# A change to a kernel

A Trainium2 kernel in raw Bass. Each change is traced through the code before it is run; then its result is given, and at the end why.

## The inputs

From the reference program:

~~~python
kernel_name = 'mk_metaformer_d2_conv_nchw128_r4_c515b0'
~~~

The reference program's inputs, by name, type and shape:

~~~text
x: float32 [4, 32, 28, 28]
L0_conv_w_shift1: float32 [32, 32, 1, 1]
L0_conv_w_add1: float32 [32, 32, 1, 1]
L0_conv_bn1_gamma: float32 [32]
L0_conv_bn1_beta: float32 [32]
L0_conv_bn1_mean: float32 [32]
L0_conv_bn1_var: float32 [32]
L0_conv_w_shift2: float32 [32, 32, 3, 3]
L0_conv_w_add2: float32 [32, 32, 3, 3]
L0_conv_bn2_gamma: float32 [32]
L0_conv_bn2_beta: float32 [32]
L0_conv_bn2_mean: float32 [32]
L0_conv_bn2_var: float32 [32]
L0_ffn_ffn_w1: float32 [33, 19, 32, 128]
L0_ffn_ffn_b1: float32 [33, 19, 128]
L0_ffn_ffn_w2: float32 [33, 19, 128, 32]
L0_ffn_ffn_b2: float32 [33, 19, 32]
L0_ffn_wq: float32 [33, 19, 32, 32]
L0_ffn_wk: float32 [33, 19, 32, 32]
L0_ffn_wv: float32 [33, 19, 32, 32]
L0_ffn_wo: float32 [33, 19, 32, 32]
L0_ffn_attn_mask: bool [33, 19]
L0_ffn_ffn_mask: bool [33, 19]
L1_conv_w1: float32 [32, 32, 3, 3]
L1_conv_b1: float32 [32]
L1_conv_w2: float32 [32, 32, 3, 3]
L1_conv_b2: float32 [32]
L1_conv_s_in: float32 [1]
L1_conv_s_a1: float32 [1]
L1_conv_s_a2: float32 [1]
L1_ffn_sigma: float32 [16]
L1_ffn_phi: float32 [1024, 16]
L1_ffn_M_u: float32 [4, 3, 32, 32]
L1_ffn_M_phi_plus: float32 [4, 16, 32, 32]
L1_ffn_M_phi_minus: float32 [4, 16, 32, 32]
L1_ffn_log_weights: float32 [4]
L1_ffn_gumbel: float32 [4]
~~~

## The kernel

This version passes the check below. Parts that the changes do not touch are left out, as marked.

~~~python
from contextlib import ExitStack, contextmanager
import concourse.bass as bass
from concourse import mybir
F32 = mybir.dt.float32
BF16 = mybir.dt.bfloat16
I32 = mybir.dt.int32
U32 = mybir.dt.uint32
U8 = mybir.dt.uint8
ALU = mybir.AluOpType
ACT = mybir.ActivationFunctionType
AX = mybir.AxisListType
ds = bass.ds
P = 128
NIMG, C, SIDE = 4, 32, 28
T = SIDE * SIDE
QU = T // 4
HT = T // 2
HROWS = SIDE // 2
PS_ = SIDE + 2
PADF = 904
NB, NOPS, HID = 33, 19, 128
STEPS = (3, 4, 3)
WARM = dict(inputs=6, means=4, deviations=4, choice=8, weights=8, exponentials=2, sums=2, copies=10)
OPW = 1024
QT, NQ = 112, 7
NK = 16
NPH = T // 2
QC, Q0 = (4 * QT, 3 * QT), (0, 4 * QT)
PR = 4
ADDS = (5, 4)
ADDED = (0, 5, 9)
LE, LO = NPH + 127, NPH + 128
MAGIC = 12582912.0
SCALE = float(C) ** -0.5
SEGS = [(0, 49, 3), (49, 98, 2), (98, 196, 1), (196, 392, 0)]
PC = dict(g=0, be=2, mu=4, va=6, cb=8, sc=10, lw=13, gu=17, sg=21, n=25)
# ... lines 37 to 43 left out
def on_scalar(c8, cg=0):
    return c8 in (1, 4, 6)
RG = 5
CQ = 8
NG = CQ + 9 * CQ
ON_ACT = [on_scalar(g % CQ) for g in range(NG)]
ACT_UPTO = [sum(ON_ACT[:g]) for g in range(NG + 1)]
DVE_UPTO = [g - a for g, a in enumerate(ACT_UPTO)]
# ... lines 52 to 65 left out
def build(nc, x, par, con, ws1, wa1c, wa1r, ws2, wa2c, wa2r, amt, fmt, fwa, fwb, aw,
          cw1, cw2, phe, pho, mpp, mpm, mu, out):
    with ExitStack() as ctx:
        def sb(name, shape, dt=F32):
            return ctx.enter_context(nc.sbuf_tensor(name, shape, dt))
        def sem(name):
            return ctx.enter_context(nc.semaphore(name))
        PS = ctx.enter_context(nc.psum_tensor("PS", [P, 8, 512], F32))
        X = sb("X", [P, T]); XN = sb("XN", [P, T])
        TMP = sb("TMP", [P, NIMG * PS_ * PS_])
        XC, SQ, SD, RS = (TMP[:, n * T:n * T + T] for n in range(4))
        SDC = sb("SDC", [P, QU]); RSC = sb("RSC", [P, QU]); Y1 = sb("Y1", [P, T])
# ... lines 78 to 81 left out
        RING = pool_[:, 0:RG * NIMG * T].rearrange("p (n b t) -> p n b t", n=RG, b=NIMG)
        arena = pool_[:, 0:2 * NQ * T]
        HO = pool_[:, 2 * NQ * T:].rearrange("p (k t) -> p k t", k=NK)
        HIDT = arena[:, 0:4 * T].rearrange("p (n t) -> p n t", n=8)
        UEV = arena[:, 0:4 * T].rearrange("p (n t) -> p n t", n=8)
        HE = sb("HE", [P, NK, NPH])
        QZ = sb("QZ", [P, 4, T])
        Y1R = QZ
        PAR = sb("PAR", [P, PC["n"]]); CON = sb("CON", [P, CC["n"]])
        WS1 = sb("WS1", [P, P]); DMK = sb("DMK", [P, 1]); CORRN = sb("CORRN", [P, C])
        WA1 = sb("WA1", [P, CQ]); WA1R = sb("WA1R", [P, C])
        WS2 = sb("WS2", [P, 9, P]); WA2 = sb("WA2", [P, 9 * CQ]); WA2R = sb("WA2R", [P, 9 * C])
        BN = sb("BN", [P, 24])
        AMT = sb("AMT", [P, NOPS * NB], U8); FMT = sb("FMT", [P, NOPS * NB], U8)
        AMF = HSUM[:, 0:NOPS * NB]; KEYT = sb("KEYT", [P, NOPS * NB])
        LOOK = sb("LOOK", [P, NOPS * NB]); NEXT = sb("NEXT", [P, NOPS]); CAND = sb("CAND", [P, NOPS]); MX8 = sb("MX8", [P, 8])
        KMAX = sb("KMAX", [P, 1]); PREV = sb("PREV", [P, 1])
        KINT = sb("KINT", [P, 1], I32); PINT = sb("PINT", [P, 1], I32)
# ... lines 100 to 103 left out
        VT = sb("VT", [P, NIMG, NQ * C])
        TOPS = sb("TOPS", [P, 2 * NQ, NIMG]); REST = sb("REST", [P, NQ, NIMG])
        MB = sb("MB", [P, NQ, P], BF16); MROW = sb("MROW", [P, T], BF16)
        IDB = sb("IDB", [P, QT], BF16); MINUS = sb("MINUS", [P, QT], BF16)
        XS9 = Y1
        UT = WS2[:, 0:8, :]
        KEYS = Y1; QT_ = QZ[:, 0, :]
        NUM = RS; DEN = SD
        PT = arena[:, 0:PR * NIMG * QC[0]].rearrange("p (n b t) -> p n b t", n=PR, b=NIMG)
        ACC = arena[:, PR * NIMG * QC[0]:(PR + 1) * NIMG * QC[0]].rearrange("p (b t) -> p b t", b=NIMG)
        CW1 = sb("CW1", [P, 9 * P]); CW2 = sb("CW2", [P, 9 * P])
        CQ1 = sb("CQ1", [P, 9 * P], BF16); CQ2 = sb("CQ2", [P, 9 * P], BF16)
        XQP = H1P[:, 0:PADF // 2].bitcast(BF16); HQP = H1P[:, PADF // 2:PADF].bitcast(BF16)
        WS1N = CQ2[:, 0:2 * C].bitcast(F32)
        WS2N = CQ1[:, 0:9 * 2 * C].bitcast(F32).rearrange("p (k m) -> p k m", k=9)
        NMG = sb("NMG", [P, 1])
        WMX = sb("WMX", [P, 2]); WRW = sb("WRW", [P, 2]); QS = sb("QS", [P, 24])
        MPP = sb("MPP", [P, 4, P]); MPM = sb("MPM", [P, 4, P]); MSC = sb("MSC", [P, 4, P])
        ASEG = sb("ASEG", [P, 2, 4, P]); MUR = sb("MUR", [P, 4, 96]); MUS = sb("MUS", [P, 4, 96])
        MUB = sb("MUB", [P, 12, P]); WSM = sb("WSM", [P, 48]); WIX = sb("WIX", [P, 8], U32)
        UPZ = CW1[:, 0:2 + 1024]
        URV = CW2[:, 0:1024]
        def con_(name, w=None, rows=P):
            a = CC[name]
            return CON[0:rows, a:a + (w or P)]
        def par_(name, i=0, w=1):
            return PAR[:, PC[name] + i:PC[name] + i + w]
        def half(ap, h):
            return ap[:, h * HT:(h + 1) * HT]
        def quarter(ap, q):
            return ap[:, q * QU:(q + 1) * QU]
        def rows(ap, h, dh=0, dw=0):
            v = ap[:, 0:PS_ * PS_].rearrange("p (a b) -> p a b", a=PS_)
            return v[:, h * HROWS + dh:h * HROWS + dh + HROWS, dw:dw + SIDE]
        def bank(b, w=HT, rows_=slice(0, P)):
            return PS[rows_, b, 0:w]
        def window(tap):
            v = Y2R.rearrange("p b (r c) -> p b r c", r=PS_)
            return v[:, :, tap // 3:tap // 3 + SIDE, tap % 3:tap % 3 + SIDE]
        def inner(b0, h, n=2):
            v = Y2R.rearrange("p b (r c) -> p b r c", r=PS_)
            return v[:, b0:b0 + n, 1 + h * HROWS:1 + h * HROWS + HROWS, 1:1 + SIDE]
        def grid(ap):
            return ap.rearrange("p (a b) -> p a b", b=SIDE)
        SEL = {True: con_("sel1", 256).rearrange("p (c m) -> p c m", c=CQ),
               False: con_("sel2", 256).rearrange("p (c m) -> p c m", c=CQ)}
        def by_image(src, n, c0=0, w=None):
            return [(slice(32 * b, 32 * b + 32), bass.AP(src.tensor, c0 + 8 * n * b, [[32 * n, 4], [n, 8], [1, w or n]])) for b in range(NIMG)]
        s = {n: sem(n) for n in (
            "sp_woke idle_src corr_in ws_rep x_low_in x_in par_in con_in wa1_in w_a_in sum_in mask_in ws2_in cw_in strip_in mst_in "
            "ln_mean ln_cent ln_sq ln_var ln_sd ln_rs ln_bc ln_out con_mean con_head "
            "bn_sd bn_ready bn_chain pads zeroed c1_done y1_ready ring_free dve_unit act_unit adder_done "
            "h1_ready c2_done y2_ready s2_done s2_ready xs9_ready xs9_chain h2_ready x1_tmp x1_ready "
            "key_chain key_ready row_done decided "
            "ffn_wa ffn_wb att_w ffn_h1 hid_act hid_dve ffn_out ffn_h bias_kept att_proj keys_done q_done v_proj v_done "
            "sc_done st_done top_step top_split top_rows row_act row_dve exp_done acc_done den_done pv_done num_out den_out att_scaled att_wo att_h "
            "wmx_part wmx_rows wmx_row wmx_bc q_sc q_chain cq_chain cq_done x2_ready q_xin cc_done cv_relu cv_q x3_ready "
            "wexp w_fill w_soft u_mixed w_chain sg_ready d_chain d_ready ar_done ut_done ut_ready urv_ready u_done uev_act uev_dve mix_done y_ready stored"
        ).split()}
        ctx.enter_context(nc.allow_non_contiguous_dma("weights' rows are short"))
        block = ctx.enter_context(nc.Block())
        @block.sync
        def _(sp):
            sp.dma_start(half(X, 0), half(x, 0)).then_inc(s["x_in"], 16)
            for q, rows_ in by_image(par, PC["n"], 0, PC["cb"]):
                sp.dma_start(PAR[q, 0:PC["cb"]], rows_).then_inc(s["par_in"], 16)
            sp.dma_start(PAR[:, PC["cb"]:], par[:, PC["cb"]:]).then_inc(s["par_in"], 16)
# ... lines 171 to 192 left out
            def fetch():
                sp.load(raw, KINT[0:1, 0:1], bass_reorder=False)
                sp.reg_mov(code, sp.snap(raw) & (OPW - 1))
                c = sp.snap(code, min_val=0, max_val=4 * NB + 7)
                op = NOPS - (sp.snap(raw, min_val=0, max_val=(NOPS + 1) * OPW - 1) >> OPW.bit_length() - 1)
                sp.reg_mov(which, (NB - (c >> 2)) * NOPS + op)
                w = sp.snap(which, min_val=0, max_val=NB * NOPS - 1)
                with sp.If((c & 1) > 0):
                    sp.dma_start(W4R[:, :, :].rearrange("p i m -> p (i m)"),
                                 aw[ds(w, 1), :, :].broadcast_to([NIMG, C, 4 * C])).then_inc(s["att_w"], 16)
                    sp.nop()
                with sp.If((c & 2) > 0):
                    sp.dma_start(W1R[:, :],
                                 fwa[ds(w, 1), :, :].broadcast_to([NIMG, C, HID + 1])).then_inc(s["ffn_wa"], 16)
                    sp.dma_start(W2S[:, :], fwb[ds(w, 1), :, :].rearrange("a h d -> (a h) d")).then_inc(s["ffn_wb"], 16)
                    sp.nop()
            sp.wait_ge(s["decided"], 1)
            fetch()
            sp.reg_mov(chosen, 1)
            with active_steps(sp, code):
                n = sp.snap(chosen, min_val=1, max_val=NB)
                sp.wait_ge(s["decided"], n + 1)
                sp.sem_inc(s["sp_woke"], 1)
                sp.reg_add(chosen, chosen, 1)
                fetch()
            sp.wait_ge(s["y_ready"], 2)
            sp.dma_start(out, Y1[:, :]).then_inc(s["stored"], 16)
            sp.wait_ge(s["stored"], 16)
        @block.gpsimd
        def _(g):
            hd = CC["head"]
            g.dma_start(CON[:, 0:QU], con[:, 0:QU]).then_inc(s["con_mean"], 16)
            g.dma_start(CON[:, QU:hd], con[:, QU:hd]).then_inc(s["con_head"], 16)
            g.dma_start(CON[:, hd:], con[:, hd:]).then_inc(s["con_in"], 16)
            g.memset(H1P[:, :], 0.0).then_inc(s["pads"], 1)
# ... lines 228 to 239 left out
            g.dma_start(CW2[:, :], cw2).then_inc(s["cw_in"], 16)
            g.wait_ge(s["ws2_in"], 256)
            for tap in range(9):
                g.tensor_copy(WS2[:, tap, :].rearrange("p (n m) -> p n m", n=4),
                              WS2N[:, tap, :].unsqueeze(1).to_broadcast([P, 4, C])).then_inc(s["ws_rep"], 1)
            g.memset(MB[:, :, :], 0.0).then_inc(s["zeroed"], 1)
            g.memset(B2C[:, :], 0.0).then_inc(s["ffn_h"], 1)
            g.memset(MINUS[:, :], -1.0).then_inc(s["zeroed"], 1)
            g.tensor_copy(IDB[:, :], con_("ident", QT)).then_inc(s["zeroed"], 1)
            g.memset(MUB[:, :, :], 0.0).then_inc(s["zeroed"], 1)
            g.wait_ge(s["ln_out"], 2)
            edge = Y2R.rearrange("p b (r c) -> p b r c", r=PS_)
            for e in (edge[:, :, 0, :], edge[:, :, PS_ - 1, :], edge[:, :, 1:1 + SIDE, 0], edge[:, :, 1:1 + SIDE, PS_ - 1]):
                g.memset(e, 0.0).then_inc(s["pads"], 1)
            g.wait_ge(s["adder_done"], 2)
            g.memset(H1P[:, :], 0.0).then_inc(s["pads"], 1)
            g.wait_ge(s["cq_done"], 2)
            g.memset(UPZ, 0.0).then_inc(s["zeroed"], 1)
            g.memset(URV, 0.0).then_inc(s["zeroed"], 1)
        @block.scalar
        def _(a):
            def norm(k, eps):
                for h in range(2):
                    a.wait_ge(s["ln_cent"], 2 * k + h + 1)
                    a.activation(half(SQ, h), half(XC, h), ACT.Square).then_inc(s["ln_sq"], 1)
                a.wait_ge(s["ln_var"], k + 1)
                a.activation(SDC[:, :], bank(2, QU), ACT.Sqrt, bias=con_(eps, 1)).then_inc(s["ln_sd"], 1)
            a.dma_start(half(X, 1), half(x, 1)).then_inc(s["x_low_in"], 16)
            a.wait_ge(s["con_head"], 16)
            a.activation(WSM[:, 44:45], con_("eps6", 1), ACT.Sqrt)
            norm(0, "eps6")
            a.wait_ge(s["par_in"], 80)
            a.activation(BN[:, 0:2], par_("va", 0, 2), ACT.Sqrt, bias=con_("eps5", 1)).then_inc(s["bn_sd"], 1)
            a.activation(WSM[:, 36:40], par_("sg", 0, 4), ACT.Sqrt).then_inc(s["sg_ready"], 1)
            a.wait_ge(s["sg_ready"], 1)
            a.activation(WSM[:, 40:44], WSM[:, 36:40], ACT.Sqrt).then_inc(s["sg_ready"], 1)
            a.wait_ge(s["w_chain"], 2)
            a.activation(WSM[:, 8:12], WSM[:, 4:8], ACT.Exp, accum_out=WSM[:, 12:13]).then_inc(s["wexp"], 1)
            a.activation(WSM[:, 44:45], con_("eps6", 1), ACT.Sqrt)
            for h in range(2):
                a.wait_ge(s["c1_done"], h + 1)
                a.activation(Y1R[:, 0:2, h * HT:h * HT + HT], PS[:, 4 - 4 * h:6 - 4 * h, 0:HT], ACT.Copy).then_inc(s["y1_ready"], 1)
            a.wait_ge(s["y1_ready"], 4)
            a.wait_ge(s["wa1_in"], 32)
# ... lines 284 to 297 left out
            for c in range(2):
                a.activation(inner(0, 0, 4)[64 * c:64 * c + 64], PS[0:64, 0:4, 0:HT].rearrange("p b (r c) -> p b r c", r=HROWS),
                             ACT.Copy).then_inc(s["y2_ready"], 1)
            a.wait_ge(s["y2_ready"], 4)
            a.wait_ge(s["w_a_in"], 64)
            for n in range(9 * CQ):
                g = CQ + n
                if n == CQ:
                    for h in range(2):
                        a.wait_ge(s["s2_done"], h + 1)
                        a.activation(rows(S2P, h, 1, 1), grid(bank(4 + h)), ACT.Copy).then_inc(s["s2_ready"], 1)
                if n in (52, 55):
                    a.wait_ge(s["u_mixed"], 4)
                    a.wait_ge(s["zeroed"], 4)
                    for b in ((n - 52) // 3 * 2, (n - 52) // 3 * 2 + 1):
                        q = slice(32 * b, 32 * b + 32)
                        a.activation(MUB[q, :, q], MUS[q, :, :].rearrange("p i (l e) -> p (i l) e", e=C), ACT.Copy).then_inc(s["d_ready"], 1)
                if n in (63, 66):
                    i = (n - 63) // 3
                    a.wait_ge(s["cq_chain"], 2 * i + 2)
                    a.activation((CQ1, CQ2)[i][:, :], (CW1, CW2)[i][:, :], ACT.Identity, bias=NMG[:, 0:1]).then_inc(s["cq_done"], 1)
                if ON_ACT[g]:
                    a.wait_ge(s["ring_free"], g - RG + 1)
                    a.activation(RING[:, g % RG, :, :].rearrange("p b (r c) -> p b r c", r=SIDE), window(n // CQ), ACT.Abs,
                                 bias=WA2[:, n:n + 1], scale=-1.0).then_inc(s["act_unit"], 1)
            a.wait_ge(s["adder_done"], 2)
# ... lines 324 to 327 left out
            code = a.alloc_register("a_code"); na = a.alloc_register("a_na"); nf = a.alloc_register("a_nf")
            a.load(code, KINT[0:1, 0:1], bass_reorder=False)
            a.reg_mov(code, a.snap(code) & (OPW - 1))
            a.reg_mov(na, 0); a.reg_mov(nf, 0)
            chosen = a.alloc_register("a_chosen")
            a.reg_mov(chosen, 1)
            with active_steps(a, code) as c:
                with a.If((c & 1) > 0):
                    k = a.snap(na, min_val=0, max_val=NB)
                    for h in range(2):
                        a.wait_ge(s["att_proj"], k * 4 + (2 * h + 1))
                        a.activation(half(QT_, h), bank(h), ACT.Copy).then_inc(s["q_done"], 1)
                    a.activation(WSM[:, 44:45], con_("eps6", 1), ACT.Exp)
                    a.wait_ge(s["v_proj"], k + 1)
                    a.activation(VT[0:QT, :, :], PS[0:QT, 4:8, 0:C * NQ], ACT.Copy).then_inc(s["v_done"], 1)
                    a.wait_ge(s["top_rows"], k * 2 + 1)
                    a.activation(MROW[:, 0:QC[0]], bank(6, QC[0]), ACT.Copy).then_inc(s["row_act"], 1)
                    def sums_out(ch):
                        a.wait_ge(s["pv_done"], k * 14 + (NQ * ch + NQ))
                        a.activation(NUM[:, Q0[ch]:Q0[ch] + QC[ch]], bank(6, QC[ch]), ACT.Copy).then_inc(s["num_out"], 1)
                    for st in range(2 * NQ):
                        ch = st // NQ
# ... lines 350 to 362 left out
                    a.wait_ge(s["att_wo"], k * 2 + 1)
                    a.activation(H[:, 0:QC[0]], bank(0, QC[0]), ACT.Copy).then_inc(s["att_h"], 1)
                    a.reg_add(na, na, 1)
                with a.If((c & 2) > 0):
                    k = a.snap(nf, min_val=0, max_val=NB)
                    a.activation(WSM[:, 44:45], con_("eps6", 1), ACT.Relu)
                    a.wait_ge(s["ffn_wa"], k * 16 + 16)
                    a.wait_ge(s["ffn_wb"], k * 16 + 16)
# ... lines 371 to 380 left out
                a.reg_add(chosen, chosen, 1)
                a.load(code, KINT[0:1, 0:1], bass_reorder=False)
                a.reg_mov(code, a.snap(code) & (OPW - 1))
            a.activation(WSM[:, 44:45], con_("eps6", 1), ACT.Sqrt)
            norm(2, "eps6")
            for i in range(2):
                for h in range(2):
                    a.wait_ge(s["cc_done"], 2 * i + h + 1)
                    a.activation(half(SQ, h), bank(4 + h), ACT.Relu, bias=QS[:, 10 + i:11 + i],
                                 scale=QS[:, 8 + i:9 + i]).then_inc(s["cv_relu"], 1)
            norm(3, "eps5")
            a.wait_ge(s["zeroed"], 6)
            for h in range(2):
                a.wait_ge(s["ln_out"], 6 + h + 1)
                lo = h * HT
                a.activation(URV[:, 1024 - lo - HT:1024 - lo], UPZ[:, 2 + lo + HT - 1:2 + lo - 1:-1],
                             ACT.Copy).then_inc(s["urv_ready"], 1)
            a.wait_ge(s["ut_done"], 1)
            a.activation(UT[:, 0:4, :], PS[:, 4, 0:512].rearrange("p (i m) -> p i m", i=4), ACT.Copy).then_inc(s["ut_ready"], 1)
            for u in range(0, 64, 2):
                a.wait_ge(s["u_done"], u + 1)
                if u >= 8:
                    a.wait_ge(s["mix_done"], u // 4 - 1)
                a.activation(UEV[:, u % 8, :], bank(u % 6), ACT.Copy).then_inc(s["uev_act"], 1)
        @block.vector
        def _(v):
            nln = 0
            nb = 1
            def bl(ins):
                nonlocal nb
                nb += 1
                ins.then_inc(s["bn_chain"], 1)
                v.wait_ge(s["bn_chain"], nb)
            def batch_norms():
                v.wait_ge(s["sum_in"], 16 * 12)
                v.tensor_reduce(BN[:, 2:3], WA1R[:, :], AX.X, ALU.add)
                bl(v.tensor_reduce(BN[:, 3:4], WA2R[:, :], AX.X, ALU.add))
                v.wait_ge(s["bn_sd"], 1)
                bl(v.reciprocal(BN[:, 4:6], BN[:, 0:2]))
                bl(v.tensor_tensor(BN[:, 6:8], BN[:, 4:6], par_("g", 0, 2), ALU.mult))
                v.tensor_scalar(BN[:, 8:10], BN[:, 6:8], -1.0, None, ALU.mult)
                v.wait_ge(s["con_in"], 16)
                bl(v.scalar_tensor_tensor(BN[:, 12:14], BN[:, 2:4], DMK[:, 0:1], par_("mu", 0, 2), ALU.mult, ALU.subtract))
                bl(v.tensor_tensor(BN[:, 14:16], BN[:, 12:14], BN[:, 6:8], ALU.mult))
                v.tensor_tensor(BN[:, 10:12], BN[:, 14:16], par_("be", 0, 2), ALU.add).then_inc(s["bn_ready"], 1)
            def norm(k, src, dst, between=None):
                for h in range(2):
                    v.wait_ge(s["ln_mean"], 2 * k + h + 1)
                    v.tensor_tensor(half(XC, h), half(src, h), bank(h), ALU.subtract).then_inc(s["ln_cent"], 1)
                if between:
                    between()
                v.wait_ge(s["ln_sd"], k + 1)
                v.reciprocal(RSC[:, :], SDC[:, :]).then_inc(s["ln_rs"], 1)
                for h in range(2):
                    v.wait_ge(s["ln_bc"], 2 * k + h + 1)
                    v.tensor_tensor(dst(h), half(XC, h), bank(h), ALU.mult).then_inc(s["ln_out"], 1)
            nw = 0
            def wl(ins):
                nonlocal nw
                nw += 1
                ins.then_inc(s["w_chain"], 1)
                v.wait_ge(s["w_chain"], nw)
            def gates():
                v.wait_ge(s["par_in"], 80)
                wl(v.tensor_tensor(WSM[:, 0:4], par_("lw", 0, 4), par_("gu", 0, 4), ALU.add))
                v.tensor_reduce(WSM[:, 13:14], WSM[:, 0:4], AX.X, ALU.max).then_inc(s["bn_chain"], 1)
                v.wait_ge(s["bn_chain"], 1)
                wl(v.tensor_scalar(WSM[:, 4:8], WSM[:, 0:4], WSM[:, 13:14], None, ALU.subtract))
            v.memset(XC[:, 0:QU], 0.0).then_inc(s["idle_src"], 1)
            v.memset(NMG[:, :], -MAGIC)
            v.memset(WSM[:, 16:24], -1.0).then_inc(s["w_fill"], 1)
            v.wait_ge(s["x_in"], 16)
            v.wait_ge(s["x_low_in"], 16)
# ... lines 454 to 472 left out
            def look_ahead():
                v.tensor_tensor(lk, b4, PREV[0:1, :].unsqueeze(2).to_broadcast([1, NOPS, NB]), ALU.is_lt)
                v.drain()
                v.tensor_tensor(lk, lk, kt, ALU.mult)
                v.drain()
                v.tensor_reduce(NEXT[0:1, :], lk, AX.X, ALU.max)
                v.drain()
                v.tensor_tensor(NEXT[0:1, :], NEXT[0:1, :], con_("opw", NOPS, 1), ALU.add)
                v.drain()
            def past():
                v.tensor_single_scalar(PINT[0:1, :], KINT[0:1, :], OPW - 4, ALU.bitwise_and)
                v.drain()
                v.tensor_copy(PREV[0:1, :], PINT[0:1, :])
                v.drain()
            v.wait_ge(s["wexp"], 1)
            v.wait_ge(s["w_fill"], 1)
            v.wait_ge(s["con_in"], 16)
            wl(v.reciprocal(WSM[:, 14:15], WSM[:, 12:13]))
# ... lines 491 to 495 left out
            wl(v.tensor_tensor(WSM[:, 32:36], WSM[:, 28:32], WSM[:, 16:20], ALU.subtract))
            v.tensor_tensor(WSM[:, 24:28], WSM[:, 32:36], WSM[:, 16:20], ALU.add).then_inc(s["w_soft"], 1)
            nq = 0
            def ql(ins):
                nonlocal nq
                nq += 1
                ins.then_inc(s["q_chain"], 1)
                v.wait_ge(s["q_chain"], nq)
            def widest():
                v.wait_ge(s["wmx_rows"], 1)
                v.tensor_reduce(WRW[0:1, :], PS[0:1, 0, 0:256].rearrange("p (a b) -> p a b", a=2), AX.X, ALU.max).then_inc(s["wmx_row"], 1)
            def scales():
                v.wait_ge(s["wmx_bc"], 1)
                ql(v.tensor_scalar(QS[:, 0:2], PS[:, 1, 0:2], 1.0 / 127.0, None, ALU.mult))
                v.reciprocal(QS[:, 2:4], QS[:, 0:2]).then_inc(s["q_sc"], 1)
                ql(v.reciprocal(QS[:, 4:7], par_("sc", 0, 3)))
                ql(v.tensor_tensor(QS[:, 8:10], QS[:, 0:2], par_("sc", 0, 2), ALU.mult))
                ql(v.reciprocal(QS[:, 12:14], QS[:, 8:10]))
                ql(v.tensor_tensor(QS[:, 14:16], par_("cb", 0, 2), QS[:, 12:14], ALU.mult))
# ... lines 515 to 517 left out
            def box(step):
                if step == 0:
                    v.wait_ge(s["s2_ready"], 2)
                    v.tensor_tensor(hs, y2[:, :, 0:SIDE], y2[:, :, 1:1 + SIDE], ALU.add).then_inc(s["xs9_chain"], 1)
                else:
                    v.wait_ge(s["xs9_chain"], step)
                if step == 1:
                    v.tensor_tensor(hs, hs, y2[:, :, 2:2 + SIDE], ALU.add).then_inc(s["xs9_chain"], 1)
                if step == 2:
                    v.tensor_tensor(xs, hs[:, 0:SIDE, :], hs[:, 1:1 + SIDE, :], ALU.add).then_inc(s["xs9_chain"], 1)
                if step == 3:
                    v.tensor_tensor(xs, xs, hs[:, 2:2 + SIDE, :], ALU.add).then_inc(s["xs9_ready"], 1)
            nd = 0
            def dl(ins):
                nonlocal nd
                nd += 1
                ins.then_inc(s["d_chain"], 1)
            def mixers(par_i, step):
                v.wait_ge(s["d_chain"], nd)
                if step == 0:
                    v.wait_ge(s["mst_in"], 16 * 6)
                    dl(v.tensor_tensor(MSC[:, :, :], MPP[:, :, :], MPM[:, :, :], (ALU.add, ALU.subtract)[par_i]))
                if step == 1:
                    v.wait_ge(s["sg_ready"], 2)
                    for i in range(4):
                        m = MSC[:, i, :].rearrange("p (g e) -> p g e", g=4)
# ... lines 544 to 550 left out
            def u_mixers(i):
                v.wait_ge(s["u_mixed"], i)
                if i == 0:
                    v.tensor_scalar(MUS[:, 0, :], MUR[:, 0, :], WSM[:, 24:25], None, ALU.mult).then_inc(s["u_mixed"], 1)
                else:
                    v.scalar_tensor_tensor(MUS[:, i, :], MUR[:, i, :], WSM[:, 24 + i:25 + i], MUS[:, i - 1, :],
                                           ALU.mult, ALU.add).then_inc(s["u_mixed"], 1)
            def quantised(i, step):
                src = (CW1, CW2)[i]
                if step == 0:
                    v.wait_ge(s["q_sc"], 1)
                    v.tensor_scalar(src[:, :], src[:, :], QS[:, 2 + i:3 + i], -128.0, ALU.mult, ALU.max).then_inc(s["cq_chain"], 1)
                if step == 1:
                    v.wait_ge(s["cq_chain"], 2 * i + 1)
                    v.tensor_scalar(src[:, :], src[:, :], 127.0, MAGIC, ALU.min, ALU.add).then_inc(s["cq_chain"], 1)
            def biases():
                ql(v.tensor_scalar(QS[:, 14:16], QS[:, 14:16], -2.0 ** 31, 2.0 ** 31, ALU.max, ALU.min))
                ql(v.tensor_scalar(QS[:, 16:18], QS[:, 14:16], MAGIC, -MAGIC, ALU.add, ALU.add))
                ql(v.tensor_tensor(QS[:, 18:20], QS[:, 14:16], QS[:, 14:16], ALU.mult))
                ql(v.tensor_scalar(QS[:, 18:20], QS[:, 18:20], 2.0 ** 44, None, ALU.is_lt))
                ql(v.tensor_tensor(QS[:, 16:18], QS[:, 16:18], QS[:, 14:16], ALU.subtract))
                ql(v.tensor_tensor(QS[:, 16:18], QS[:, 16:18], QS[:, 18:20], ALU.mult))
                ql(v.tensor_tensor(QS[:, 16:18], QS[:, 16:18], QS[:, 14:16], ALU.add))
                ql(v.tensor_tensor(QS[:, 10:12], QS[:, 16:18], QS[:, 8:10], ALU.mult))
            v.wait_ge(s["mask_in"], 32)
            nk = 0
            def kl(ins):
                nonlocal nk
                nk += 1
                ins.then_inc(s["key_chain"], 1)
                v.wait_ge(s["key_chain"], nk)
# ... lines 582 to 631 left out
            def decide(count):
                v.wait_ge(s["row_done"], count)
                row = PS[0:1, 6, 0:NOPS]
                v.tensor_reduce(KMAX[0:1, :], row, AX.X, ALU.max)
                v.drain()
                v.scalar_tensor_tensor(CAND[0:1, :], row, KMAX[0:1, :], NEXT[0:1, :], ALU.is_equal, ALU.mult)
                v.drain()
                v.tensor_reduce(KMAX[0:1, :], CAND[0:1, :], AX.X, ALU.max)
                v.drain()
                v.tensor_copy(KINT[0:1, :], KMAX[0:1, :]).then_inc(s["decided"], 1)
                v.drain()
            def residual():
                v.tensor_tensor(X[:, :], X1[:, :], H[:, :], ALU.add).then_inc(s["x2_ready"], 1)
# ... lines 645 to 654 left out
            with active_steps(v, code) as c:
# ... lines 656 to 678 left out
                    def added(ch, i):
                        st, w = NQ * ch + i, QC[ch]
                        v.wait_ge(s["exp_done"], k * 28 + (2 * st + 2))
                        if i > 1:
                            v.wait_ge(s["acc_done"], k * ADDED[2] + (ADDED[ch] + i - 1))
                        v.tensor_tensor(ACC[0:QT, :, 0:w], PT[0:QT, (st - 1) % PR, :, 0:w] if i == 1 else ACC[0:QT, :, 0:w],
                                        PT[0:QT, st % PR, :, 0:w], ALU.add).then_inc(s["acc_done"], 1)
# ... lines 686 to 716 left out
                v.reg_add(chosen, chosen, 1)
                v.load(code, KINT[0:1, 0:1], bass_reorder=False)
                v.reg_mov(code, v.snap(code) & (OPW - 1))
            norm(2, X, lambda h: half(XN, h))
            def hold(src, recip, low, high, tmp):
                ql(v.tensor_scalar(tmp, src, recip, low, ALU.mult, ALU.max))
                ql(v.tensor_scalar(tmp, tmp, high, MAGIC, ALU.min, ALU.add))
            v.wait_ge(s["pads"], 7)
            for h in range(2):
                v.wait_ge(s["ln_out"], 4 + h + 1)
                hold(half(XN, h), QS[:, 4:5], -128.0, 127.0, half(SD, h))
                v.tensor_scalar(rows(XQP, h, 1, 1), grid(half(SD, h)), -MAGIC, None, ALU.add).then_inc(s["q_xin"], 1)
            for h in range(2):
                v.wait_ge(s["cv_relu"], h + 1)
                hold(half(SQ, h), QS[:, 5:6], 0.0, 255.0, half(XC, h))
                v.tensor_scalar(rows(HQP, h, 1, 1), grid(half(XC, h)), -MAGIC, None, ALU.add).then_inc(s["cv_q"], 1)
            for h in range(2):
                v.wait_ge(s["cv_relu"], 2 + h + 1)
                hold(half(SQ, h), QS[:, 6:7], 0.0, 255.0, half(SD, h))
                ql(v.tensor_scalar(half(RS, h), half(SD, h), -MAGIC, None, ALU.add))
                v.scalar_tensor_tensor(half(X1, h), half(RS, h), par_("sc", 2), half(X, h), ALU.mult, ALU.add).then_inc(s["x3_ready"], 1)
            v.wait_ge(s["x3_ready"], 2)
            v.wait_ge(s["zeroed"], 6)
            norm(3, X1, lambda h: UPZ[:, 2 + h * HT:2 + (h + 1) * HT])
            v.wait_ge(s["ut_done"], 2)
            v.tensor_copy(UT[:, 4:8, :], PS[:, 5, 0:512].rearrange("p (i m) -> p i m", i=4)).then_inc(s["ut_ready"], 1)
            for u in range(1, 64, 2):
                v.wait_ge(s["u_done"], u + 1)
                if u >= 8:
                    v.wait_ge(s["mix_done"], u // 4 - 1)
                v.tensor_copy(UEV[:, u % 8, :], bank(u % 6)).then_inc(s["uev_dve"], 1)
            v.wait_ge(s["mix_done"], 16)
            x3 = X1[:, :].rearrange("p (t a) -> p t a", a=2)
            y = Y1[:, :].rearrange("p (t a) -> p t a", a=2)
            for a2 in range(2):
                v.tensor_tensor(y[:, :, a2], x3[:, :, a2], bank(6 + a2), ALU.add).then_inc(s["y_ready"], 1)
        @block.tensor
        def _(t):
            def mm(out_, lhsT, rhs, start=True, stop=True):
                return t.matmul(out_, lhsT, rhs, start=start, stop=stop, skip_group_check=True)
            def keep_warm(n, src=CON, b=3):
                for _ in range(n):
                    mm(bank(b, QU), src[:, 0:P], src[:, 0:QU])
            def bridge(b=3):
                mm(bank(b, 1), con_("ident"), CON[:, 0:1])
            def spread(h, to):
                for q in (2 * h, 2 * h + 1):
                    last = mm(PS[:, to + h, QU * (q % 2):QU * (q % 2) + QU], con_("spread", 512)[:, P * q:P * q + P], RSC[:, :])
                return last
            def norm(k, src, ready=None):
                for h in range(2):
                    if k == 0:
                        t.wait_ge(s["x_low_in" if h else "x_in"], 16)
                    if ready:
                        t.wait_ge(s[ready], h + 1)
                    mm(bank(h), con_("bones"), half(src, h)).then_inc(s["ln_mean"], 1)
                keep_warm(WARM["means"])
                for q in range(4):
                    t.wait_ge(s["ln_sq"], 2 * k + q // 2 + 1)
                    last = mm(PS[32 * q:32 * q + 32, 2, 0:QU], con_("vsel", C), quarter(SQ, q))
                last.then_inc(s["ln_var"], 1)
                keep_warm(WARM["deviations"])
                if k == 0:
                    t.wait_ge(s["con_head"], 16)
                t.wait_ge(s["ln_rs"], k + 1)
                for h in range(2):
                    spread(h, 0).then_inc(s["ln_bc"], 1)
# ... lines 784 to 788 left out
            for h in range(2):
                t.wait_ge(s["ln_out"], h + 1)
                for b in range(NIMG):
                    q = slice(32 * b, 32 * b + 32)
                    last = mm(bank(4 - 4 * h + b), WS1[q, :], half(XN, h)[q, :])
                last.then_inc(s["c1_done"], 1)
            def group(g, fresh=False):
                t.wait_ge(s["dve_unit"], DVE_UPTO[g + 1])
                t.wait_ge(s["act_unit"], ACT_UPTO[g + 1])
                for h in range(2):
                    for b in range(NIMG):
                        last = mm(PS[32 * b:32 * b + 32, 6 + h, 0:HT], SEL[ON_ACT[g]][:, g % CQ, :], half(RING[:, g % RG, b, :], h), fresh, False)
                last.then_inc(s["ring_free"], 1)
# ... lines 802 to 839 left out
            norm(1, X1, "x1_ready")
            t.wait_ge(s["ln_out"], 3)
            def token_row():
                mm(PS[0:1, 6, 0:32], H[:, 0:1], con_("ident", 32)).then_inc(s["row_done"], 1)
                keep_warm(WARM["choice"])
# ... lines 845 to 852 left out
            with active_steps(t, code) as c:
                keep_warm(WARM["weights"])
                with t.If((c & 1) > 0):
                    k, n = t.snap(na, min_val=0, max_val=NB), t.snap(chosen, min_val=1, max_val=NB)
                    t.wait_ge(s["zeroed"], 4)
                    t.wait_ge(s["att_w"], k * 16 + 16)
                    t.wait_ge(s["x2_ready"], n)
# ... lines 860 to 909 left out
                    def weigh(st):
# ... lines 911 to 917 left out
                        def sums(of, start, stop):
                            for b in range(NIMG):
                                last = mm(bank(7, QC[ch], slice(32 * b, 32 * b + 32)), con_("ones", C, QT), of[0:QT, b, 0:QC[ch]], start, stop)
                            return last
                        if i > ADDS[ch]:
                            sums(PT[:, st % PR, :, :], i == ADDS[ch] + 1, False)
                        if i == NQ - 1:
                            t.wait_ge(s["acc_done"], k * ADDED[2] + ADDED[ch + 1])
                            sums(ACC, False, True).then_inc(s["den_done"], 1)
                        for b in range(NIMG):
                            last = mm(bank(6, QC[ch], slice(32 * b, 32 * b + 32)), VT[0:QT, b, C * i:C * i + C],
# ... lines 929 to 936 left out
                    for ch in range(2):
# ... lines 938 to 940 left out
                        for b in range(NIMG):
                            q = slice(32 * b, 32 * b + 32)
                            last = mm(bank(ch, QC[ch], q), W4R[q, 3, :], NUM[q, Q0[ch]:Q0[ch] + QC[ch]])
                        last.then_inc(s["att_wo"], 1)
# ... lines 945 to 947 left out
                with t.If((c & 2) > 0):
# ... lines 949 to 951 left out
                    for h in range(2):
                        for b in range(NIMG):
                            q = slice(32 * b, 32 * b + 32)
                            mm(bank(4 * h + b), W1R[q, 0:HID], half(H, h)[q]).then_inc(s["ffn_h1"], 1)
                    for h in range(2):
# ... lines 957 to 968 left out
                t.reg_add(chosen, chosen, 1)
                t.load(code, KINT[0:1, 0:1], bass_reorder=False)
                t.reg_mov(code, t.snap(code) & (OPW - 1))
            n = t.snap(chosen, min_val=1, max_val=NB + 1)
            t.wait_ge(s["x2_ready"], n)
            norm(2, X)
            t.wait_ge(s["cq_done"], 2)
            for i, (w, src) in enumerate(((CQ1, XQP), (CQ2, HQP))):
                for h in range(2):
                    for tap in range(9):
                        if h == 0 and tap in (0, 6):
                            t.wait_ge(s["cv_q" if i else "q_xin"], tap // 6 + 1)
                        last = mm(grid(bank(4 + h)), w[:, P * tap:P * tap + P], rows(src, h, tap // 3, tap % 3), tap == 0, tap == 8)
                    last.then_inc(s["cc_done"], 1)
            norm(3, X1, "x3_ready")
            t.wait_ge(s["ln_out"], 8)
            def direct(a2):
                for n, (lo, hi, sgm) in enumerate(SEGS):
                    for lag in range(3):
                        c0 = 2 + a2 - lag + 2 * lo
                        last = mm(PS[:, 6 + a2, lo:hi], MUB[:, 3 * sgm + lag, :], UPZ[:, c0:c0 + 2 * (hi - lo) - 1:2],
                                  start=(n == 0 and lag == 0), stop=False)
                return last
            t.wait_ge(s["d_ready"], 4)
            direct(0)
            t.wait_ge(s["urv_ready"], 2)
            for c in range(2):
                for i in range(4):
                    a0 = 1024 - 255 - c - 256 * i
                    last = mm(PS[:, 4 + c, P * i:P * i + P], URV[:, a0:a0 + 255:2], con_("ident"))
                last.then_inc(s["ut_done"], 1)
            direct(1).then_inc(s["ar_done"], 1)
            t.wait_ge(s["ut_ready"], 2)
            t.wait_ge(s["strip_in"], 32)
            def filtered(u):
                grp, b = u // 4, u % 4
                g, a2, odd = grp // 4, (grp // 2) % 2, grp % 2
                c = a2 ^ odd
                if u >= 6:
                    t.wait_ge(s["uev_act" if u % 2 == 0 else "uev_dve"], (u - 6) // 2 + 1)
                for i in range(4):
                    n = NPH - P * i
                    for kk in range(4):
                        k = 4 * g + kk
                        if not odd:
                            m = HE[:, k, 0:n]
                        else:
                            m = HO[:, k, 1:1 + n] if a2 else HO[:, k, 0:n]
                        last = mm(PS[32 * kk:32 * kk + 32, u % 6, P * i:NPH], UT[:, 4 * c + i, 32 * b:32 * b + 32], m,
                                  i == 0, i == 3)
                last.then_inc(s["u_done"], 1)
            def mixed(grp):
                g, a2, odd = grp // 4, (grp // 2) % 2, grp % 2
                t.wait_ge(s["uev_act"], 2 * grp + 2)
                t.wait_ge(s["uev_dve"], 2 * grp + 2)
                for lo, hi, sgm in SEGS:
                    for b in range(4):
                        last = mm(PS[32 * b:32 * b + 32, 6 + a2, lo:hi], ASEG[:, odd, sgm, 32 * g:32 * g + 32],
                                  UEV[:, (4 * grp + b) % 8, lo:hi], False, False)
                last.then_inc(s["mix_done"], 1)
            for grp in range(16):
                for b in range(4):
                    filtered(4 * grp + b)
                if grp:
                    mixed(grp - 1)
            mixed(15)
def _constants():
    import numpy as np
    con = np.zeros((P, CC["n"]), np.float32)
    p = np.arange(P)
    con[:, CC["ident"]:CC["ident"] + P] = np.eye(P)
    con[:, CC["nident"]:CC["nident"] + P] = -np.eye(P)
    con[:, CC["bones"]:CC["bones"] + P] = (p[:, None] // 32 == p[None, :] // 32) / 32.0
    for c8 in range(8):
        for b in range(4):
            con[32 * b:32 * b + 32, CC["sel1"] + 32 * c8 + 8 * b + c8] = 1.0
            con[32 * b:32 * b + 32, CC["sel2"] + 32 * c8 + 8 * b + c8] = 2.0
    for r in range(P):
        cg, b, c8 = r // 32, (r // 8) % 4, r % 8
        if not on_scalar(c8, cg):
            con[32 * b:32 * b + 32, CC["corr"] + r] = -1.0
            con[r, CC["dmask"]] = 1.0
        con[r, CC["perm"] + 32 * b + 8 * cg + c8] = 1.0
    con[:, CC["ones"]:CC["ones"] + P] = 1.0
    for b in range(NIMG):
        con[[64, 96], CC["dsel"] + 40 * b:CC["dsel"] + 40 * b + 8] = 1.0
        con[32 * b:32 * b + 32, CC["vsel"] + 8 * b:CC["vsel"] + 8 * b + 8] = 1.0 / 32.0
        for q in range(4):
            a = CC["spread"] + P * q + 32 * b
            con[32 * q + 8 * b, a:a + 32] = 1.0
    con[:, CC["eps5"]] = 1e-5
    con[:, CC["eps6"]] = 1e-6
    con[:, CC["iota"]:CC["iota"] + 4] = np.arange(4)
    con[:, CC["opw"]:CC["opw"] + NOPS] = OPW * (NOPS - np.arange(NOPS))
    con[:, CC["blk4"]:CC["blk4"] + NB] = 4.0 * (NB - np.arange(NB))
    return con
def _diag(w):
    import numpy as np
    z = np.zeros((NIMG, C, w.shape[1], NIMG, C), w.dtype)
    for b in range(NIMG):
        z[b, :, :, b, :] = w
    return z.reshape(P, w.shape[1], P)
def _layout(i):
# ... lines 1072 to 1074 left out
    co_of_bc = np.tile(np.arange(C), NIMG)
# ... lines 1076 to 1095 left out
    def mst(m):
        return m.reshape(4, 4, 4, C, C).transpose(2, 3, 0, 1, 4).reshape(P, 4, P)
    def conv(w):
        return _diag(w.reshape(C, C, 9).transpose(1, 2, 0)).reshape(P, 9 * P)
    return {
        "x": i["x"].reshape(P, T), "par": par, "con": _constants(),
        "ws1": _diag(i["L0_conv_w_shift1"].reshape(C, 1, C).transpose(2, 1, 0)).reshape(P, P),
        "wa1c": np.tile(i["L0_conv_w_add1"].reshape(C, C).T, (NIMG, 1)),
        "wa1r": i["L0_conv_w_add1"].reshape(C, C)[co_of_r],
        "ws2": ws2r,
        "wa2c": np.tile(wa2.transpose(1, 2, 0).reshape(C, 9 * C), (NIMG, 1)),
# ... lines 1107 to 1116 left out
def kernel(**inputs):
    import numpy as np
    import concourse.bacc as bacc
    from concourse.bass_utils import run_bass_kernel_spmd
    arrays = {k: np.ascontiguousarray(v) for k, v in _layout({k: np.asarray(v) for k, v in inputs.items()}).items()}
    nc = bacc.Bacc("TRN2", target_bir_lowering=False, num_devices=1)
    args = [nc.dram_tensor(f"in_{n}", a.shape, mybir.dt.from_np(a.dtype), kind="ExternalInput").ap() for n, a in arrays.items()]
    out = nc.dram_tensor("out_y", (P, T), F32, kind="ExternalOutput").ap()
    build(nc, *args, out)
    r = run_bass_kernel_spmd(nc, [{f"in_{n}": a for n, a in arrays.items()}], core_ids=[0])
    return r.results[0]["out_y"].reshape(NIMG, C, SIDE, SIDE)
~~~

## The check

Each version is built for the chip and then run in the instruction-level simulator with its race detector on. The run must end, and the outputs must be finite and agree with the reference within bounds. A version can fail by a data race, a semaphore race, a deadlock, NaN or inf, wrong values, a read of memory that it has not written, or a refusal by the build. The simulator fills memory that was never written with NaN and refuses most reads of bytes that still belong to an earlier tile. The race detector takes semaphore waits and drains, with what follows from them, as order. Queue order serves between TensorE's matmuls and transposes, except in the row-tile case below; on another engine it does not order a compute instruction's write after an earlier compute instruction's read, whatever the distance. It also counts as data races, when nothing orders them, two engines on one PSUM bank and 32-partition quadrant, reads included; two matmuls from different row tiles of one tiling mode into one bank and quadrant; and two Pool instructions in which different Q7 cores both read or both write the same 16 partitions, the cores being counted from each operand's start partition. A wait on an engine's compute instruction covers its earlier compute instructions. Most reads of SBUF or PSUM bytes last written under another tensor's name are refused, padding included.

## Change 1, to the kernel above

~~~diff
--- before.py
+++ after.py
@@ -120,7 +120,8 @@
         WMX = sb("WMX", [P, 2]); WRW = sb("WRW", [P, 2]); QS = sb("QS", [P, 24])
         MPP = sb("MPP", [P, 4, P]); MPM = sb("MPM", [P, 4, P]); MSC = sb("MSC", [P, 4, P])
         ASEG = sb("ASEG", [P, 2, 4, P]); MUR = sb("MUR", [P, 4, 96]); MUS = sb("MUS", [P, 4, 96])
-        MUB = sb("MUB", [P, 12, P]); WSM = sb("WSM", [P, 48]); WIX = sb("WIX", [P, 8], U32)
+        MUL = sb("MUL", [P, 4, C]); ULAG = QZ
+        WSM = sb("WSM", [P, 48]); WIX = sb("WIX", [P, 8], U32)
         UPZ = CW1[:, 0:2 + 1024]
         URV = CW2[:, 0:1024]
         def con_(name, w=None, rows=P):
@@ -158,7 +159,7 @@
             "ffn_wa ffn_wb att_w ffn_h1 hid_act hid_dve ffn_out ffn_h bias_kept att_proj keys_done q_done v_proj v_done "
             "sc_done st_done top_step top_split top_rows row_act row_dve exp_done acc_done den_done pv_done num_out den_out att_scaled att_wo att_h "
             "wmx_part wmx_rows wmx_row wmx_bc q_sc q_chain cq_chain cq_done x2_ready q_xin cc_done cv_relu cv_q x3_ready "
-            "wexp w_fill w_soft u_mixed w_chain sg_ready d_chain d_ready ar_done ut_done ut_ready urv_ready u_done uev_act uev_dve mix_done y_ready stored"
+            "wexp w_fill w_soft u_mixed w_chain sg_ready d_chain d_ready lags_in ut_done ut_ready urv_ready u_done uev_act uev_dve mix_done y_ready stored"
         ).split()}
         ctx.enter_context(nc.allow_non_contiguous_dma("weights' rows are short"))
         block = ctx.enter_context(nc.Block())
@@ -246,7 +247,6 @@
             g.memset(B2C[:, :], 0.0).then_inc(s["ffn_h"], 1)
             g.memset(MINUS[:, :], -1.0).then_inc(s["zeroed"], 1)
             g.tensor_copy(IDB[:, :], con_("ident", QT)).then_inc(s["zeroed"], 1)
-            g.memset(MUB[:, :, :], 0.0).then_inc(s["zeroed"], 1)
             g.wait_ge(s["ln_out"], 2)
             edge = Y2R.rearrange("p b (r c) -> p b r c", r=PS_)
             for e in (edge[:, :, 0, :], edge[:, :, PS_ - 1, :], edge[:, :, 1:1 + SIDE, 0], edge[:, :, 1:1 + SIDE, PS_ - 1]):
@@ -306,12 +306,11 @@
                     for h in range(2):
                         a.wait_ge(s["s2_done"], h + 1)
                         a.activation(rows(S2P, h, 1, 1), grid(bank(4 + h)), ACT.Copy).then_inc(s["s2_ready"], 1)
-                if n in (52, 55):
+                if n == 52:
                     a.wait_ge(s["u_mixed"], 4)
-                    a.wait_ge(s["zeroed"], 4)
-                    for b in ((n - 52) // 3 * 2, (n - 52) // 3 * 2 + 1):
-                        q = slice(32 * b, 32 * b + 32)
-                        a.activation(MUB[q, :, q], MUS[q, :, :].rearrange("p i (l e) -> p (i l) e", e=C), ACT.Copy).then_inc(s["d_ready"], 1)
+                    for lag in range(3):
+                        q = slice(32 * lag, 32 * lag + 32)
+                        a.activation(MUL[q, :, :], MUS[q, :, C * lag:C * lag + C], ACT.Copy).then_inc(s["d_ready"], 1)
                 if n in (63, 66):
                     i = (n - 63) // 3
                     a.wait_ge(s["cq_chain"], 2 * i + 2)
@@ -389,7 +388,7 @@
                     a.activation(half(SQ, h), bank(4 + h), ACT.Relu, bias=QS[:, 10 + i:11 + i],
                                  scale=QS[:, 8 + i:9 + i]).then_inc(s["cv_relu"], 1)
             norm(3, "eps5")
-            a.wait_ge(s["zeroed"], 6)
+            a.wait_ge(s["zeroed"], 5)
             for h in range(2):
                 a.wait_ge(s["ln_out"], 6 + h + 1)
                 lo = h * HT
@@ -736,7 +735,7 @@
                 ql(v.tensor_scalar(half(RS, h), half(SD, h), -MAGIC, None, ALU.add))
                 v.scalar_tensor_tensor(half(X1, h), half(RS, h), par_("sc", 2), half(X, h), ALU.mult, ALU.add).then_inc(s["x3_ready"], 1)
             v.wait_ge(s["x3_ready"], 2)
-            v.wait_ge(s["zeroed"], 6)
+            v.wait_ge(s["zeroed"], 5)
             norm(3, X1, lambda h: UPZ[:, 2 + h * HT:2 + (h + 1) * HT])
             v.wait_ge(s["ut_done"], 2)
             v.tensor_copy(UT[:, 4:8, :], PS[:, 5, 0:512].rearrange("p (i m) -> p i m", i=4)).then_inc(s["ut_ready"], 1)
@@ -983,21 +982,17 @@
             norm(3, X1, "x3_ready")
             t.wait_ge(s["ln_out"], 8)
             def direct(a2):
-                for n, (lo, hi, sgm) in enumerate(SEGS):
-                    for lag in range(3):
-                        c0 = 2 + a2 - lag + 2 * lo
-                        last = mm(PS[:, 6 + a2, lo:hi], MUB[:, 3 * sgm + lag, :], UPZ[:, c0:c0 + 2 * (hi - lo) - 1:2],
-                                  start=(n == 0 and lag == 0), stop=False)
+                for lo, hi, sgm in SEGS:
+                    for b in range(NIMG):
+                        last = mm(PS[32 * b:32 * b + 32, 6 + a2, lo:hi], MUL[0:96, sgm, :],
+                                  ULAG[0:96, b, a2 + 2 * lo:a2 + 2 * hi - 1:2], False, False)
                 return last
-            t.wait_ge(s["d_ready"], 4)
-            direct(0)
             t.wait_ge(s["urv_ready"], 2)
             for c in range(2):
                 for i in range(4):
                     a0 = 1024 - 255 - c - 256 * i
                     last = mm(PS[:, 4 + c, P * i:P * i + P], URV[:, a0:a0 + 255:2], con_("ident"))
                 last.then_inc(s["ut_done"], 1)
-            direct(1).then_inc(s["ar_done"], 1)
             t.wait_ge(s["ut_ready"], 2)
             t.wait_ge(s["strip_in"], 32)
             def filtered(u):
@@ -1024,13 +1019,18 @@
                 for lo, hi, sgm in SEGS:
                     for b in range(4):
                         last = mm(PS[32 * b:32 * b + 32, 6 + a2, lo:hi], ASEG[:, odd, sgm, 32 * g:32 * g + 32],
-                                  UEV[:, (4 * grp + b) % 8, lo:hi], False, False)
+                                  UEV[:, (4 * grp + b) % 8, lo:hi], grp in (0, 2) and lo == 0, False)
                 last.then_inc(s["mix_done"], 1)
             for grp in range(16):
                 for b in range(4):
                     filtered(4 * grp + b)
                 if grp:
                     mixed(grp - 1)
+                if grp == 12:
+                    t.wait_ge(s["d_ready"], 3)
+                    t.wait_ge(s["lags_in"], 192)
+                    direct(0)
+                    direct(1)
             mixed(15)
 def _constants():
     import numpy as np
~~~

### Trace

1. The diff in order:
 - Allocations: `MUB` [128, 12, 128] goes. `MUL` [128, 4, 32] is added, and `ULAG = QZ` is a new name for the [128, 4, 784] tensor.
 - Semaphore list: `ar_done` goes, `lags_in` comes.
 - Pool engine: the memset of `MUB`, with its increment of `zeroed`, goes.
 - Scalar, ring loop: four copies into `MUB` at n = 52 and 55 become three copies into `MUL` at n = 52, each incrementing `d_ready`. The wait for `zeroed` 4 there goes.
 - Scalar and Vector tail: `zeroed` 6 becomes 5.
 - Tensor: `direct` reads `MUL` and `ULAG`, into banks 6 and 7 with start False. Its calls move from around the `ut_done` block to after `grp == 12`, behind waits for `d_ready` 3 and `lags_in` 192.
 - Tensor: `mixed` takes start True at grp 0 and 2 for `lo == 0`.

2. Space. `MUB` took 12*128*4 = 6144 bytes per partition and `MUL` takes 4*32*4 = 512. `ULAG` is an alias. Use falls by 5632 bytes, so no space question arises.

3. Are the counts of `zeroed` still consistent? The Pool engine's increments are now `MB` 1, `MINUS` 2, `IDB` 3, `UPZ` 4, `URV` 5. The tail waits for 5 need both `UPZ` and `URV`, as the old 6 did. That closes the tail.

4. The attention branch still has `t.wait_ge(s["zeroed"], 4)`. It used to be met by `MUB`'s memset and is now met by the memset of `UPZ`. Can that close a cycle? The Pool engine reaches it after `ln_out` 2, `adder_done` 2 and `cq_done` 2. `cq_done` comes from Scalar at n = 63 and 66 of the ring loop, and Scalar passes `adder_done` 2 itself before it enters its steps. None of those waits on attention, so the wait is later but can be met. No cycle here.

5. The copies into `MUL`. For lag 0, 1, 2 the quadrants are 0:32, 32:64 and 64:96. The output `MUL[q, :, :]` is [32, 4, 32] and the input `MUS[q, :, 32*lag:32*lag+32]` is [32, 4, 32] out of a row of 4*96. Shapes agree, and start partitions are equal on both sides. `a.wait_ge(s["u_mixed"], 4)` orders them after the four `u_mixers`, of which the last writes `MUS[:, 3, :]`. `d_ready` ends at 3, which is what the new wait asks. Partitions 96 to 127 of `MUL` stay unwritten, and `MUL[0:96, sgm, :]` does not read them. This access is sound.

6. Do the new start flags lose sums? The groups run with a2 = (grp // 2) % 2, so grp 0 is the first into bank 6 and grp 2 the first into bank 7. With `lo == 0`, each b starts once in its own 32-partition quadrant. The Trainium skill's PSUM page says that `first_mm` clears the bits of the whole bank over the quadrants written. So columns 0:49 are overwritten with bits set, and the segments 49:98, 98:196 and 196:392 find clear bits and overwrite. Groups 1 and 3 and later ones have start False and add. `direct`, at grp 12, follows `mixed(11)` and adds too. Accumulation comes out whole.

7. Does moving `direct` upset other banks? The `ut_done` matmuls go to banks 4 and 5, and `filtered` uses `u % 6`, banks 0 to 5. Banks 6 and 7 are read by Vector only after `mix_done` 16. No new collision appears. `direct`'s operands are K = 96 rows and 32 output columns, and the moving slice `a2 + 2*lo : a2 + 2*hi - 1 : 2` gives hi - lo columns: for (196, 392) with a2 = 1 it is 393:784:2, which is 196 elements ending at 783. In bounds.

8. Who writes `ULAG`? `direct` needs, in each of the quadrants 0, 1 and 2, the layer-normalised row at lag 0, 1 or 2, for each of four images. The normalised data is written by `norm(3, X1, lambda h: UPZ[...])` to `UPZ`, in rows of (image, channel). Moving it to `ULAG[32*lag.., b, :]` crosses partitions, and the 192 = 12 * 16 in `t.wait_ge(s["lags_in"], 192)` matches 12 DMAs, 3 lags by 4 images.

9. Where are those 12 DMAs? The diff has no hunk in the `block.sync` body, and none adds a `dma_start` on the Pool engine or Scalar. The printed end of the sync body goes from the step loop straight to `sp.wait_ge(s["y_ready"], 2)`, then stores `Y1`. Pool ends with the memset of `URV`.

10. Could a left-out line hold the increment? `lags_in` is a new entry in the name list. Before the change `s["lags_in"]` would have been a missing key, and the passing code was built, so no unchanged line can name it. The hunk headers also rule out an unshown change: offsets go +1 after the first hunk, 0 after `MUB`'s memset, -1 after the Scalar loop, and stay at -1 until the hunk headed `-983 +982`. Every line of the difference is shown. Nothing increments `lags_in`; its only use is the wait.

11. Run of the tail: grp 0 to 12 run their `filtered` calls; `mixed(11)` brings `mix_done` to 12. Tensor passes `d_ready` 3 and then stands at `lags_in` >= 192 with a value of 0. `mixed(12)` never runs, so Scalar and Vector stop on later `u_done` or `mix_done` values, `y_ready` stays at 0, and the sync engine waits for 2. The output is never stored.

12. Remaining: `ar_done` is gone from the list. No printed line waits on it; a left-out wait would be a missing key at build. Left-out lines do not show it, so that stays a small chance. Without the hang, `ULAG` would hold stale contents of `QZ`, which ranks behind since the matmul that reads it is never issued.

13. Weighing: the wait for `lags_in` is unmet on every schedule and data set, and the earlier changed places are sound. The forecast is a hang on the Tensor engine at `grp == 12`.

Verdict before the run: it deadlocks (chance of passing: 2 in 100).

### Result

The version deadlocked.

~~~text
DeadlockException: Deadlock detected!
simulate(): machine quiescent with 40 timeline(s) still parked — deadlock:
  The program has branches, so an instruction said to be still to come may never run.
  Core 0: PE is stuck at I-4469 (Matmult, kernel.py:755): lags_in (Sem203) is 0 and must be >= 192. Nothing found on this core adds to it.
  Core 0: SP is stuck at I-265 (DMACopy, kernel.py:220): y_ready (Sem211
~~~

## Trying a fix

Steps 9 to 11 found it: PE at I-4469 needs `lags_in` (Sem203) at 192, sees 0, and SP's `y_ready` wait follows; the message is cut there. The repair supplies step 8's twelve transfers, after `ln_out` 8, on the idle sync queue.

~~~diff
--- before.py
+++ after.py
@@ -217,4 +217,9 @@
                 sp.reg_add(chosen, chosen, 1)
                 fetch()
+            sp.wait_ge(s["ln_out"], 8)
+            for lag in range(3):
+                for b in range(NIMG):
+                    sp.dma_start(ULAG[32 * lag:32 * lag + 32, b, :],
+                                 UPZ[32 * b:32 * b + 32, 2 - lag:2 - lag + T]).then_inc(s["lags_in"], 16)
             sp.wait_ge(s["y_ready"], 2)
             sp.dma_start(out, Y1[:, :]).then_inc(s["stored"], 16)
~~~

Twelve increments of 16 give 192, and column j of each `ULAG` row holds `UPZ` column 2 - lag + j, as the old `c0` did. `ln_out` 8 follows the zero memsets, both halves of the norm and the last matmuls of the steps, so source and `QZ` should be free. The risks are an unprinted use of `QZ` not covered by that wait, or a left-out wait on `zeroed`; both look small. Chance of passing: 88 in 100.

The patched version passed the check.

The pass confirms that the twelve transfers bring `lags_in` to 192 and that no second fault in the tail was hidden behind the wait. It cures the fault, since the rows that `direct` reads are now written, and keeps the whole change. Each transfer waits for both halves of the last norm, so none overlaps the second half. The patched version was not run on a chip.

## Why change 1 failed

The deciding rule is in the code and the message: a wait for at least a count needs increments that sum to at least that count. Before the change `direct` read `UPZ` in place, in the partitions where the norm had written it, so Tensor's own wait for `ln_out` was enough and no transfer was needed. Raising the semaphore alone would have left `QZ`'s old contents under `ULAG`.

A chip would hang as well (not run): the Trainium skill's page on debugging hangs lists an unsatisfiable set of semaphore waits as a usual cause.

The trace in hindsight. The forecast was right. Steps 8 to 11 decided it: the missing data, the absence of any `dma_start` for it, the proof from the new key and the hunk offsets that no left-out line could increment the semaphore, and the run of the tail up to `mixed(11)`. The doubt over unseen lines, the removed `ar_done` in step 12, is settled: the program was built and reached the wait. The second fault named there, `ULAG` holding stale `QZ` contents, is absent from the patched version, which writes those rows first.

To carry over. When a change adds a semaphore and a wait on it, add up the increments that reach the name. If the wait guards a buffer, aliased or not, also find the instruction or transfer that writes the bytes that are read after it.
